# A change to a kernel

A Trainium2 kernel in raw Bass. Each change is traced through the code before it is run; then its result is given, and at the end why.

## The inputs

From the reference program:

~~~python
kernel_name = 'mk_xattn_ffn_d1_seqx_r4_7fadb3'
~~~

The reference program's inputs, by name, type and shape:

~~~text
x: float32 [4, 512, 512]
ctx_2048: float32 [4, 512, 512]
itok_BxS_0_1023: int32 [4, 512]
L0_xattn_W_kvc: float32 [512, 128]
L0_xattn_W_dq: float32 [512, 192]
L0_xattn_W_uq: float32 [192, 2048]
L0_xattn_W_qr: float32 [192, 1024]
L0_xattn_W_uk: float32 [128, 2048]
L0_xattn_W_kr: float32 [128, 64]
L0_xattn_W_uv: float32 [128, 2048]
L0_xattn_W_o: float32 [2048, 512]
L0_ffn_gate_w: float32 [2048, 512]
L0_ffn_gate_b: float32 [2048]
L0_ffn_val_w: float32 [2048, 512]
L0_ffn_val_b: float32 [2048]
L0_ffn_out_w: float32 [512, 2048]
L0_ffn_out_b: float32 [512]
~~~

## The kernel

This version passes the check below. Parts that the changes do not touch are left out, as marked.

~~~python
from contextlib import ExitStack
import numpy as np
import concourse.bass as bass
from concourse import mybir
ALU = mybir.AluOpType
ACT = mybir.ActivationFunctionType
AX = mybir.AxisListType
F32 = mybir.dt.float32
BF16 = mybir.dt.bfloat16
F16 = mybir.dt.float16
I32 = mybir.dt.int32
U32 = mybir.dt.uint32
P = 128
BATCH, LQ, LK, DM = 4, 512, 512, 512
H, HD, ROPE, KVC, QC = 16, 128, 64, 128, 192
# ... lines 16 to 20 left out
SCALE = float(1.0 / np.sqrt(HD + ROPE).astype(np.float32))
# ... lines 22 to 24 left out
TOK = BATCH * LQ
T = TOK // P
KD = DM // P
NG = 4
# ... lines 29 to 35 stand in the diff
WC = WCOL // WCH
def wait(eng, sem, value):
    if not (isinstance(value, int) and value <= 0):
        eng.wait_ge(sem, value)
def build(nc, x, ctxT, itok, itokT, cs, cosn, sinn, wkvc, wdq, uqT, ukT, uvT, wo, qr, kr, gate, val, outw,
# ... lines 41 to 43 left out
    with ctx:
# ... lines 45 to 48 left out
        bank = [ctx.enter_context(nc.psum_tensor(f"bank{n}", [P, 512], F32)) for n in range(8)]
        ps_s = bank[0:2]
        ps_pt, ps_ol = bank[2:4]
# ... lines 52 to 59 stand in the diff
        kv_cT = sb("kv_cT", [P, TOK])
        kropeT = sb("kropeT", [P, TOK])
# ... lines 62 to 64 left out
        ones = sb("ones", [P, P])
# ... lines 66 to 75 left out
        key_c = early[:, 64:80]
        rank = early[:, 80:96]
        val_c = early[:, 96:112].bitcast(F16).rearrange("p (t n) -> p t n", n=2)
        bad = early[:, 128:192].rearrange("p (n t) -> p n t", n=4)
        seg_s = sb("seg_s", [P, T])
# ... lines 81 to 93 left out
        xf = x_all[:, :, :].rearrange("p t n -> p (t n)")
        seg_r = xf[:, 0:2048].bitcast(I32)
# ... lines 96 to 101 stand in the diff
        wo_sb = ternf[:, 0:8192].rearrange("p (h n) -> p h n", h=H)
        ukT_sb = ternf[:, 8192:10240].rearrange("p (h n) -> p h n", h=H)
        uvT_sb = ternf[:, 10240:12288].rearrange("p (h n) -> p h n", h=H)
# ... lines 105 to 108 left out
        uqT_sb = stage[:, :, :].rearrange("p m c -> p (m c)").rearrange("p (h n) -> p h n", h=H)
        vof = sb("vo", [P, H * DM])[:, :]
        vo = vof.bitcast(F16).rearrange("p (h s n) -> p h s n", h=H, s=2)
# ... lines 112 to 116 left out
        stf = stage[:, :, :].rearrange("p m c -> p (m c)")
# ... lines 118 to 125 left out
        uqk2l = ph[:, 6144:7168].rearrange("p (h n) -> p h n", h=H // 2)
        qr1 = ph[:, 7168:9216].rearrange("p (s h n) -> p s h n", s=2, h=H // 2)
        qr2h = ph[:, 9216:10240].rearrange("p (h n) -> p h n", h=H // 2)
# ... lines 129 to 134 left out
        wdq_sb = sb("wdq_sb", [P, KD, 256])
# ... lines 136 to 138 left out
        qcs = sb("qcs", [P, 3, 2, P], F16)
        csT = sb("csT", [P, 2, P])
        cs_sb = sb("cs_sb", [P, 2 * P])
        win = sb("win", [P, 4 * LK])
        qr_in = win[:, LK:4 * LK]
        ol_few = sb("ol_few", [P, 2, P])
        sums = sb("sums", [P, 110])
        ssq = sums[:, 0:80].rearrange("p (s n c) -> p s n c", s=2, n=5)
        ssum = sums[:, 80:90].rearrange("p (s n) -> p s n", s=2)
        bound = sums[:, 90:100].rearrange("p (s n) -> p s n", s=2)
        bexp = sums[:, 100:105].bitcast(I32)
        up = sb("up", [P, 5])
        inv = sums[:, 105:110]
        undo = sb("undo", [P, 3])
        def key_windows(W):
            KB, HU = NARROW if W == 1 else P, GH // W
# ... lines 155 to 172 left out
        kr_sb = ql[1]
        qrt = [sb(f"qrt{n}", [P, GH // 2, P]) for n in range(2)]
        tA = sb("tA", [P, GH // 2, P])
        sel = tA
        tB = sb("tB", [P, GH // 2, P])
        pr_all = sb("pr_all", [P, 2, 512])
        pr = [pr_all[:, n, :] for n in range(2)]
        cosn_sb, sinn_sb = pr
# ... lines 181 to 183 left out
        nm4 = [sb(f"nm{n}", [P, GH]) for n in range(2)]
        psplit = sb("psplit", [P, 2, 512], F16)
        pt_sb = sb("pt_sb", [P, 512])
# ... lines 187 to 198 stand in the diff
            xnT_ready qc_ready p_ready qr_ready rstd_ready sums_done w_round tern_done
            asum_red gam_ps gam_a
# ... lines 201 to 206 left out
        S = {n: sem(n) for n in names}
        block = ctx.enter_context(nc.Block())
        @block.sync
# ... lines 210 to 231 stand in the diff
                for m, w in enumerate((gate, val, outw)):
                    sp.dma_start(stage[:, m, :], w[bass.ds(c, 1)].rearrange("o p n -> (o p) n")).then_inc(S["st_ld"], 16)
            sp.wait_ge(S["uqk_ps"], NG)
            pieces(0)
            with sp.Fori(1, WCH) as i:
                sp.wait_ge(S["sums_done"], NM * i)
                pieces(i)
            sp.wait_ge(S["sums_done"], NM * WCH)
# ... lines 240 to 251 left out
            sp.wait_ge(S["ql_done"], T * NG)
            sp.wait_ge(S["qr_done"], T * NG)
            sp.dma_start(ob_sb, out_b.partition_broadcast(P)).then_inc(S["bias_ld"], 16)
        @block.tensor
        def _(pe):
            def latent_keys(b):
                pe.wait_ge(S[f"ctx_ld{b}"], 16)
                wait(pe, S["kv_ev"], b - 1)
                for k in range(KD):
# ... lines 261 to 286 stand in the diff
                                     start=True, stop=True)
                    mm = nc.tensor.matmul(b[half:half + 64, j * P:(j + 1) * P], uqT_sb[:, h, P:QC], ukT_sb[:, h, :],
                                          start=True, stop=True)
                mm.then_inc(S["uqk_ps"], 1)
            def turn_x(i):
                wait(pe, S["kv_ready"], i)
                pe.wait_ge(S["xn_ready"], i + 1)
                for k in range(KD):
                    mm = nc.tensor.transpose(ps_prep[:, k * P:(k + 1) * P], xn[:, k * P:(k + 1) * P], identf[:, :])
                mm.then_inc(S["xt_done"], 1)
            def latent_q(i):
                pe.wait_ge(S["xnT_ready"], i + 1)
                pe.wait_ge(S["cs_ld"], (i + 1) * 16)
                for j in range(2):
                    for k in range(KD):
                        nc.tensor.matmul(ps_prep[:, j * P:(j + 1) * P], wdq_sb[:, k, j * P:(j + 1) * P], xnT[:, k, :],
                                         start=(k == 0), stop=(k == KD - 1))
# ... lines 304 to 339 stand in the diff
                mask = mask4[:, 0:KW]
                scores_read = S["exp_done" if W == 1 else "sub_done"]
                def turn_keys(i):
                    pe.wait_ge(S["qc_ready"], i + 1)
                    for w in range(W):
                        mm = nc.tensor.transpose(ps_prep[0:KB, w * P:(w + 1) * P], kwin[:, w * KB:(w + 1) * KB], identf[:, :])
                    mm.then_inc(S["kt_done"], 1)
                def project(i, g):
# ... lines 348 to 350 left out
                    for j in range(GH):
                        h = g * GH + j
                        o = ps_qa[:, j * P:(j + 1) * P]
# ... lines 354 to 360 stand in the diff
                        c = g * GH // 2 + j
                        o = ps_qb[:, j * P:(j + 1) * P]
# ... lines 363 to 365 left out
                        mm = nc.tensor.matmul(o, qr2l[:, c % 4, :], qcs[:, 1 + c // 4, 0, :], start=False, stop=True)
                    mm.then_inc(S["qr_done"], 1)
# ... lines 368 to 404 left out
                def out_proj(U, i, u, ended=None):
# ... lines 406 to 408 left out
                    for j in range(HU):
                        h = u * HU + j
                        for w, q in ((0, 0), (0, 1), (1, 0)):
                            mm = nc.tensor.matmul(ps_out[:, :], ol[u % 2][:, q, j, :], vo[:, h, w, :],
                                                  start=(h + w + q == 0), stop=(h == H - 1 and w == 1))
                    mm.then_inc(ended or S["op_done"], 1)
                def tile(i, first=False, last=False):
# ... lines 416 to 421 stand in the diff
                            turn_keys(i)
                        if u % W == 0:
                            if g < NG - 1:
# ... lines 425 to 432 left out
                        if not (first and u == 0):
                            mix(U - 1, i if u else i - 1)
                        if not (first and u <= 1):
# ... lines 436 to 446 stand in the diff
                pe.wait_ge(S["asum_red"], 1)
                pe.wait_ge(S["qc_ready"], WCH + 1)
                nc.tensor.matmul(ps_prep[:, 0:NM], ones[:, :], asum1[:, :], start=True, stop=True).then_inc(S["gam_ps"], 1)
# ... lines 450 to 528 left out
        def _(act):
            def xT_out(i):
                act.wait_ge(S["xt_done"], i + 1)
                wait(act, S["qc_done"], i)
                nc.scalar.copy(xnT[:, :, :], ps_prep[:, :].rearrange("p (k n) -> p k n", k=KD)).then_inc(S["xnT_ready"], 1)
            def q_out(i):
# ... lines 535 to 542 left out
                nc.scalar.activation(csT[:, :, :], ps_prep[:, 2 * P:4 * P].rearrange("p (k n) -> p k n", k=2),
                                     ACT.Identity, scale=undo[:, 2:3]).then_inc(S["qc_hi"], 1)
            count = [0]
            def square(src, side, n, columns=None):
                for c in columns or range(0, src.shape[1], 1024):
                    w = min(1024, src.shape[1] - c)
                    nc.scalar.activation(psplit[:, :, :].rearrange("p s n -> p (s n)")[:, 0:w], src[:, c:c + w], ACT.Square,
                                         accum_out=ssq[:, side, n, c // 1024:c // 1024 + 1]).then_inc(S["squared"], 1)
                    count[0] += 1
                    act.wait_ge(S["squared"], count[0])
# ... lines 553 to 576 stand in the diff
                    ins = nc.scalar.activation(uqk2h[to:to + 64, g * GH:(g + 1) * GH, :],
# ... lines 578 to 606 stand in the diff
                nm, sm = ([r[:, 0:HU] for r in rs] for rs in (nm4, sm4))
                def keys_out(i):
                    act.wait_ge(S["kt_done"], i + 1)
                    wait(act, S["pv_done"], i * NU)
                    nc.scalar.activation(kvwin[:, 0, :, :], ps_prep[0:KB, 0:W * P].rearrange("p (w n) -> p w n", w=W),
                                         ACT.Identity, scale=up[0:KB, 4:5]).then_inc(S["kv_hi"], 1)
# ... lines 613 to 640 left out
                def tile(i, first=False, last=False, sums=False, terns=False):
                    for u in range(NU):
# ... lines 643 to 645 left out
                        if W == 1:
                            act.wait_ge(S["nm_done"], U + 1)
                            wait(act, S["p_split"], U - 1)
                            for j in range(HU):
                                ins = nc.scalar.activation(pr[u % 2][:, j * KW:(j + 1) * KW], ps_s[u % 2][:, j * KW:(j + 1) * KW], ACT.Exp,
                                                           scale=SCALE, bias=nm[u % 2][:, j:j + 1], accum_out=sm[u % 2][:, j:j + 1])
                            ins.then_inc(S["exp_done"], 1)
                        else:
                            act.wait_ge(S["sub_done"], U + 1)
                            nc.scalar.activation(pr[u % 2], pr[u % 2], ACT.Exp, scale=SCALE).then_inc(S["exp_done"], 1)
                        if u % W == 0:
# ... lines 657 to 659 left out
                                ql_out(i + 1, 0)
                            if g == 2 and not last:
# ... lines 662 to 667 stand in the diff
                            round_w(i, g)
                        if u % W == 0 and g < NM and sums:
                            if g == 0:
                                act.wait_ge(S["st_ld"], (i + 1) * 16 * NM)
                            nc.scalar.activation(stage[:, g, :], stage[:, g, :], ACT.Abs,
                                                 accum_out=asum[:, g, bass.ds(i, 1)]).then_inc(S["sums_done"], 1)
# ... lines 674 to 676 left out
                        if not (first and u == 0):
                            ol_high(U - 1, (u - 1) % 2)
                        if u == W and not last:
# ... lines 680 to 688 stand in the diff
                act.wait_ge(S["bias_step"], 1)
# ... lines 690 to 746 left out
        def _(pool):
# ... lines 748 to 765 left out
            nc.gpsimd.memset(ssq[:, :, :, :], 0.0).then_inc(S["pool_const"], 1)
            pool.wait_ge(S["pool_const"], 7)
            nc.gpsimd.memset(ssq[:, 1, 2:5, 0:1], 1.0 / P).then_inc(S["pool_const"], 1)
            pool.wait_ge(S["pool_const"], 8)
            nc.gpsimd.memset(ssq[:, 1, 3, 0:1], float(DM) / P)
            nc.gpsimd.memset(qcs[:, :, :, :], 0.0).then_inc(S["zeros"], 1)
            nc.gpsimd.memset(sxs[:, :, :], 0.0)
# ... lines 773 to 779 stand in the diff
                pool.wait_ge(S["cs_idx"], i + 1)
                nc.gpsimd.tensor_tensor(carry_p[:, :], mhalf[:, :], mhalf[:, :], ALU.add)
                nc.gpsimd.indirect_dma_start(cs_sb[:, :], None, cs, bass.IndirectOffsetOnAxis(ap=idx_cs[:, :].bitcast(U32), axis=0)) \
                    .then_inc(S["cs_ld"], 16)
# ... lines 784 to 796 stand in the diff
                rc = [r[:, 0:HU] for r in rc4]
                def rope_add(i, g):
                    G = i * NG + g
                    pool.wait_ge(S["rope_ab"], G + 1)
                    wait(pool, S["sc_done"], (G - 1) * W)
                    nc.gpsimd.tensor_tensor(qrt[g % 2][:, :, :], tA[:, :, :], tB[:, :, :], ALU.add).then_inc(S["qr_ready"], 1)
# ... lines 803 to 838 left out
                nc.gpsimd.tensor_copy(idx_y[:, :], idx[:, bass.ds(t, 1)]).then_inc(S["y_idx"], 1)
# ... lines 840 to 883 left out
        def _(dve):
# ... lines 885 to 895 left out
            def stepped(ins):
                ins.then_inc(S["sort_step"], 1)
                step[0] += 1
                dve.wait_ge(S["sort_step"], step[0])
            stepped(nc.vector.tensor_scalar(val_c[:, :, 1], seg_i[:, :], -1.0, float(LK + LOOKBACK), ALU.max, ALU.min))
            stepped(nc.vector.scalar_tensor_tensor(out=key_c[:, :], in0=val_c[:, :, 1], scalar=float(LQ), in1=lpos_i[:, :],
                                                   op0=ALU.mult, op1=ALU.add))
            stepped(nc.vector.tensor_scalar(key_r, seg_r, -1.0, float(LK + LOOKBACK), ALU.max, ALU.min))
            stepped(nc.vector.scalar_tensor_tensor(out=key_r.rearrange("p (b n) -> p b n", b=BATCH),
# ... lines 905 to 937 stand in the diff
                scale_step[0] += 1
                dve.wait_ge(S["scale_step"], scale_step[0])
            def scales(n, columns):
# ... lines 941 to 955 stand in the diff
            stepped(nc.vector.tensor_scalar(base[:, :], base[:, :], float(LK - NARROW), None, ALU.min))
            nc.vector.tensor_scalar(bad[:, 0, :], least, 0.0, None, ALU.is_lt)
# ... lines 958 to 968 left out
            def low(dst, src, n, high, rows=slice(0, P)):
                return nc.vector.scalar_tensor_tensor(out=dst, in0=src, scalar=up[rows, n:n + 1], in1=high,
                                                      op0=ALU.mult, op1=ALU.subtract)
            def stats(i, bn, aggr, veps):
                nc.vector.bn_stats(st6[:, :], x_all[:, bass.ds(i, 1), :].rearrange("p o n -> p (o n)")).then_inc(bn, 1)
                dve.wait_ge(bn, i + 1)
                nc.vector.memset(carry[:, :], 0.0)
                nc.vector.bn_aggr(mv[:, :], st6[:, :]).then_inc(aggr, 1)
                dve.wait_ge(aggr, i + 1)
                nc.vector.tensor_scalar(ve[:, :], mv[:, 1:2], EPS, None, ALU.add).then_inc(veps, 1)
            def norm(i, rs, done):
                dve.wait_ge(rs, i + 1)
                nc.vector.tensor_scalar(xn[:, :], x_all[:, bass.ds(i, 1), :].rearrange("p o n -> p (o n)"),
                                        mv[:, 0:1], rstd[:, :], ALU.subtract, ALU.mult).then_inc(done, 1)
            def q_low(i):
                dve.wait_ge(S["qc_hi"], i + 1)
# ... lines 985 to 1027 stand in the diff
                mask, maskt = mask4[:, 0:KW], maskt4[:, 0:KW]
                mx, sm, rc, nm = ([r[:, 0:HU] for r in rs] for rs in (mx4, sm4, rc4, nm4))
# ... lines 1030 to 1033 left out
                def windows(i, off):
                    wait(dve, S["sc_done"], i * NU)
# ... lines 1036 to 1068 left out
                def tile(i, first=False, last=False):
                    for u in range(NU):
# ... lines 1071 to 1098 left out
                        if W > 1:
                            nc.vector.tensor_reduce(sm[u % 2][:, :], p3, AX.X, ALU.add).then_inc(S["sum_done"], 1)
                            dve.wait_ge(S["sum_done"], U + 1)
                        nc.vector.reciprocal(rc[u % 2][:, :], sm[u % 2][:, :]).then_inc(S["rec_done"], 1)
                        if u % W == 0 and W > 1:
                            if g < NG - 1:
                                rope_mul(i, g + 1)
# ... lines 1106 to 1112 stand in the diff
                        if last and u in (0, 2):
                            stats(u // 2, S["bn2"], S["aggr2"], S["veps2"])
# ... lines 1115 to 1119 left out
                        if u == 1 and not first:
                            add_out(i - 1, S["op_done"], i * NU)
                        if u % W == 0 and g == 2 and not last:
# ... lines 1123 to 1133 stand in the diff
                dve.wait_ge(S["sums_done"], NM * WCH)
                nc.vector.tensor_reduce(asum1[:, :], asum[:, :, :], AX.X, ALU.add).then_inc(S["asum_red"], 1)
                dve.wait_ge(S["gam_ps"], 1)
                nc.vector.tensor_scalar(gam[:, :], ps_prep[:, 0:NM], 1.0 / (DM * HID), 1e-5, ALU.mult, ALU.max).then_inc(S["gam_a"], 1)
                dve.wait_ge(S["gam_a"], 1)
                stepb = [0]
                def stepped_b(ins):
                    ins.then_inc(S["bias_step"], 1)
# ... lines 1142 to 1256 left out
    half = ROPE // 2
    inv = (np.float32(1.0) / np.float32(10000.0) ** (np.arange(half, dtype=np.float32) / np.float32(half))).astype(np.float32)
# ... lines 1259 to 1261 left out
    cosn = np.concatenate([cos.T] * 4, axis=0)
    sinn = np.concatenate([-sin.T, -sin.T, sin.T, sin.T], axis=0)
# ... lines 1264 to 1298 left out
~~~

## The check

Each version is built for the chip and then run in the instruction-level simulator with its race detector on. The run must end, and the outputs must be finite and agree with the reference within bounds. A version can fail by a data race, a semaphore race, a deadlock, NaN or inf, wrong values, a read of memory that it has not written, or a refusal by the build. The simulator fills memory that was never written with NaN and refuses most reads of bytes that still belong to an earlier tile.

## Change 1, to the kernel above

~~~diff
--- before.py
+++ after.py
@@ -29,7 +29,7 @@
 GH = H // NG
 FC = 4
 FK = HID // P
-SCALE_STEPS = 7
+SCALE_STEPS = (6, 14, 21)
 NM = 3
 WCOL = DM * HID // P
 WCH = 8
@@ -52,8 +52,9 @@
         ps_qa, ps_qb = bank[4:6]
         ps_out, ps_prep = bank[6:8]
         kv_bank = (ps_s[0], ps_qa)
-        uqk_banks = ((ps_qa, ps_qb), (ps_s[0], ps_s[1]))
-        vo_banks = (ps_s[0], ps_s[1], ps_pt, ps_out)
+        uqk_banks = ((ps_qa, ps_qb), (ps_s[0], ps_qb), (ps_pt, ps_out), (ps_ol, ps_out))
+        vo_banks = (ps_s[1], ps_pt, ps_out)
+        kr_banks = ((ps_qb, ps_s[1]), (ps_pt, ps_out))
         ps_g, ps_v, ps_tr = (ps_qa, ps_s[0]), (ps_qb, ps_s[1]), (ps_pt, ps_ol)
         ps_o, ps_xt = bank[6:8]
         x_all = sb("x_all", [P, T, DM])
@@ -96,6 +97,7 @@
         key_r = xf[:, 2048:4096]
         onehot = xf[:, 4096:6144].bitcast(F16).rearrange("p (b t n) -> p b t n", b=2, t=4)
         sort_junk = xf[:, 6144:6656]
+        square_junk = xf[:, 7168:7680].bitcast(F16)
         lrow_i = xf[:, 6656:7168].bitcast(I32)
         tern = sb("tern", [P, NM, WCOL], BF16)
         ternf = tern[:, :, :].rearrange("p m c -> p (m c)").bitcast(F32)
@@ -187,12 +189,13 @@
         ptT = pt_sb[:, :].bitcast(F16)
         maskt4 = sb("maskt", [P, LK], BF16)
         y_sb = pt_sb[:, :]
+        kr_part = (pt_sb[:, :], win[:, 0:LK])
         small = sb("small", [P, 14 + FC])
         gx, sx, dx, mh, dh, sh, so, sxr, warm = (small[:, n:n + 1] for n in range(9))
         sgv, mh4 = small[:, 12:14], small[:, 14:14 + FC]
-        names = """const_ld seg_ld ctx_ld0 ctx_ld1 ctx_ld2 ctx_ld3 kvw_ld uw_ld vow_ld x0_ld x_ld qw_ld cs_ld st_ld bias_ld stored
+        names = """const_ld seg_ld ctx_ld0 ctx_ld1 ctx_ld2 ctx_ld3 kvw_ld uk_ld uq_ld uv_ld wo_ld0 wo_ld1 wo_ld2 wo_ld3 x0_ld x1_ld x_ld wdq_ld qr_ld cs_ld st_ld bias_ld stored
             pool_const zeros sort_step onehot_ready perm_ps idx_ready seg_ready edge_ps
-            flag_ready cs_idx y_idx kv_ps kv_ev kr_ps kr_mul kr_ready uqk_ps uqk_ev vo_ps vo_ev
+            flag_ready rank_done cs_idx y_idx kv_ps kv_ev kr_ps kr_mul kr_ready uqk_ps uqk_ev vo_ps vo_ev
             sc_done pt_done pv_done ql_done qr_done op_done xt_done qc_done kt_done
             max_done sub_done sum_done rec_done ol_ready rope_ab out_added win_copied mask_parts
             win_ready bn_done aggr_done veps_done xn_ready exp_done pt_ready ql_ready kv_ready
@@ -210,22 +213,24 @@
         def _(sp):
             sp.dma_start(seg_i[:, :], itokT).then_inc(S["seg_ld"], 16)
             sp.dma_start(seg_r, itok.partition_broadcast(P)).then_inc(S["seg_ld"], 16)
-            sp.dma_start(pr_all[:, 0, :], cosn).then_inc(S["const_ld"], 16)
-            sp.dma_start(pr_all[:, 1, :], sinn).then_inc(S["const_ld"], 16)
             sp.dma_start(wkvc_sb[:, :, :], wkvc.rearrange("(k p) n -> p k n", p=P)).then_inc(S["kvw_ld"], 16)
             sp.dma_start(kr_sb[:, 0:2, :], kr).then_inc(S["kvw_ld"], 16)
             def context(b):
                 sp.dma_start(ctx_sb[:, b, :, :], ctxT[b].rearrange("(k p) n -> p k n", p=P)).then_inc(S[f"ctx_ld{b}"], 16)
             context(0)
             context(1)
-            sp.dma_start(uqT_sb, uqT.rearrange("(h p) n -> p h n", p=P)).then_inc(S["uw_ld"], 16)
-            sp.dma_start(ukT_sb, ukT.rearrange("(h p) n -> p h n", p=P)).then_inc(S["uw_ld"], 16)
+            sp.dma_start(pr_all[:, 0, :], cosn).then_inc(S["const_ld"], 16)
+            sp.dma_start(pr_all[:, 1, :], sinn).then_inc(S["const_ld"], 16)
             context(2)
-            sp.dma_start(wdq_sb[:, :, :], wdq.rearrange("(k p) n -> p k n", p=P)).then_inc(S["qw_ld"], 16)
-            sp.dma_start(qr_in[:, :], qr).then_inc(S["qw_ld"], 16)
             context(3)
-            sp.dma_start(uvT_sb, uvT.rearrange("(h p) n -> p h n", p=P)).then_inc(S["vow_ld"], 16)
-            sp.dma_start(wo_sb, wo.rearrange("(h p) n -> p h n", p=P)).then_inc(S["vow_ld"], 16)
+            sp.dma_start(uvT_sb, uvT.rearrange("(h p) n -> p h n", p=P)).then_inc(S["uv_ld"], 16)
+            for r in range(4):
+                heads = slice(4 * r, 4 * r + 4)
+                sp.dma_start(wo_sb[:, heads, :], wo.rearrange("(h p) n -> p h n", p=P)[:, heads, :]).then_inc(S[f"wo_ld{r}"], 16)
+            sp.dma_start(wdq_sb[:, :, :], wdq.rearrange("(k p) n -> p k n", p=P)).then_inc(S["wdq_ld"], 16)
+            sp.dma_start(qr_in[:, :], qr).then_inc(S["qr_ld"], 16)
+            sp.dma_start(ukT_sb, ukT.rearrange("(h p) n -> p h n", p=P)).then_inc(S["uk_ld"], 16)
+            sp.dma_start(uqT_sb, uqT.rearrange("(h p) n -> p h n", p=P)).then_inc(S["uq_ld"], 16)
             sp.dma_start(b_sb[:, 0, :], gate_b.rearrange("(p n) -> p n", p=P)).then_inc(S["b_ld"], 16)
             sp.dma_start(b_sb[:, 1, :], val_b.rearrange("(p n) -> p n", p=P)).then_inc(S["b_ld"], 16)
             def pieces(c):
@@ -261,26 +266,23 @@
                     mm = nc.tensor.matmul(kv_bank[b % 2][:, :], wkvc_sb[:, k, :], ctx_sb[:, b, k, :],
                                           start=(k == 0), stop=(k == KD - 1))
                 mm.then_inc(S["kv_ps"], 1)
-            pe.wait_ge(S["kvw_ld"], 32)
-            latent_keys(0)
-            for b in range(BATCH):
-                if b < BATCH - 1:
-                    latent_keys(b + 1)
+            def sorted_rows(b):
                 pe.wait_ge(S["onehot_ready"], 4 * (b + 1))
                 for r in range(4):
                     for q in range(4):
                         mm = nc.tensor.matmul(ps_ol[:, 2 * (4 * b + r):2 * (4 * b + r) + 2], onehot[:, b % 2, q, r * P:(r + 1) * P],
                                               val_c[:, 4 * b + q, :], start=(q == 0), stop=(q == 3))
                 mm.then_inc(S["perm_ps"], 1)
+            def rotary_keys(b):
                 pe.wait_ge(S["kv_ev"], b + 1)
-                wait(pe, S["kr_mul"], 2 * b)
-                nc.tensor.matmul(ps_s[1][:, :], kr_sb[:, 0, :], kv_cT[:, b * LK:(b + 1) * LK], start=True, stop=True)
-                nc.tensor.matmul(ps_pt[:, :], kr_sb[:, 1, :], kv_cT[:, b * LK:(b + 1) * LK],
-                                 start=True, stop=True).then_inc(S["kr_ps"], 1)
+                wait(pe, S["kr_mul"], 2 * (b - 1))
+                for n in range(2):
+                    mm = nc.tensor.matmul(kr_banks[b % 2][n][:, :], kr_sb[:, n, :], kv_cT[:, b * LK:(b + 1) * LK],
+                                          start=True, stop=True)
+                mm.then_inc(S["kr_ps"], 1)
             def query_product(g):
-                wait(pe, S["uqk_ev"], 2 * (g - 1))
-                a, b = uqk_banks[g % 2]
-                half = 64 * (g // 2)
+                a, b = uqk_banks[g]
+                half = 64 * (g % 2)
                 for j in range(GH):
                     h = g * GH + j
                     nc.tensor.matmul(a[:, j * P:(j + 1) * P], uqT_sb[:, h, 0:P], ukT_sb[:, h, :],
@@ -304,36 +306,58 @@
                 nc.tensor.transpose(ps_prep[:, 2 * P:3 * P], cs_sb[:, 0:P], identf[:, :])
                 nc.tensor.transpose(ps_prep[:, 3 * P:4 * P], cs_sb[:, P:2 * P], identf[:, :]).then_inc(S["qc_done"], 1)
             def totals(n, columns):
-                wait(pe, S["scale_step"], n)
                 pe.wait_ge(S["sum_step"], n + 1)
-                nc.tensor.matmul(ps_out[:, 0:2 * (columns.stop - columns.start)], ones[:, :], ssum[:, :, columns],
+                nc.tensor.matmul(ps_ol[:, 256 + 16 * n:256 + 16 * n + 2 * (columns.stop - columns.start)], ones[:, :], ssum[:, :, columns],
                                  start=True, stop=True).then_inc(S["tot_ps"], 1)
-            pe.wait_ge(S["zeros"], 1)
-            pe.wait_ge(S["uw_ld"], 32)
+            def edges():
+                pe.wait_ge(S["pool_const"], 6)
+                pe.wait_ge(S["seg_ready"], 1)
+                pe.wait_ge(S["idx_ready"], 1)
+                for n in range(2):
+                    mm = nc.tensor.matmul(ps_ol[:, 32 + n * T:32 + (n + 1) * T], sel[:, n, :], seg_s[:, :], start=True, stop=True)
+                mm.then_inc(S["edge_ps"], 1)
+            def output_products(heads):
+                for h in heads:
+                    pe.wait_ge(S[f"wo_ld{h // 4}"], 16)
+                    wait(pe, S["vo_ev"], h - 2)
+                    nc.tensor.matmul(vo_banks[h % 3][:, :], uvT_sb[:, h, :], wo_sb[:, h, :],
+                                     start=True, stop=True).then_inc(S["vo_ps"], 1)
+            pe.wait_ge(S["kvw_ld"], 32)
+            latent_keys(0)
+            latent_keys(1)
+            sorted_rows(0)
+            sorted_rows(1)
+            latent_keys(2)
+            sorted_rows(2)
+            sorted_rows(3)
+            rotary_keys(0)
+            edges()
+            rotary_keys(1)
+            latent_keys(3)
+            rotary_keys(2)
+            turn_x(0)
+            rotary_keys(3)
+            totals(0, slice(0, 1))
+            pe.wait_ge(S["uv_ld"], 16)
+            pe.wait_ge(S["kr_mul"], 2 * BATCH)
+            output_products(range(0, 5))
+            pe.wait_ge(S["wdq_ld"], 16)
+            latent_q(0)
+            totals(1, slice(2, 5))
+            output_products(range(5, 7))
+            pe.wait_ge(S["uk_ld"], 16)
+            pe.wait_ge(S["uq_ld"], 16)
             query_product(0)
-            totals(0, slice(1, 5))
-            pe.wait_ge(S["pool_const"], 6)
-            pe.wait_ge(S["seg_ready"], 1)
-            pe.wait_ge(S["idx_ready"], 1)
-            for n in range(2):
-                mm = nc.tensor.matmul(ps_ol[:, 32 + n * T:32 + (n + 1) * T], sel[:, n, :], seg_s[:, :], start=True, stop=True)
-            mm.then_inc(S["edge_ps"], 1)
-            pe.wait_ge(S["kr_mul"], 2 * BATCH)
+            output_products(range(7, 9))
             query_product(1)
+            output_products(range(9, 10))
+            totals(2, slice(1, 2))
+            output_products(range(10, H))
+            pe.wait_ge(S["vo_ev"], H)
             query_product(2)
-            turn_x(0)
+            pe.wait_ge(S["flag_ready"], 1)
+            pe.wait_ge(S["scale_step"], SCALE_STEPS[1] + 1)
             query_product(3)
-            pe.wait_ge(S["qw_ld"], 32)
-            latent_q(0)
-            totals(1, slice(0, 1))
-            def output_products(heads):
-                pe.wait_ge(S["vow_ld"], 32)
-                pe.wait_ge(S["uqk_ev"], 2 * NG)
-                pe.wait_ge(S["scale_step"], SCALE_STEPS + 1)
-                for h in heads:
-                    wait(pe, S["vo_ev"], h - 3)
-                    nc.tensor.matmul(vo_banks[h % 4][:, :], uvT_sb[:, h, :], wo_sb[:, h, :],
-                                     start=True, stop=True).then_inc(S["vo_ps"], 1)
             def phase1(W):
                 NU, HU = NG * W, GH // W
                 KB, KW, kwin, krz, kvwin, ol = key_windows(W)
@@ -354,7 +378,7 @@
                         for w, q in ((0, 0), (0, 1), (1, 0)):
                             nc.tensor.matmul(o, uqk1[:, w, h, :], qcs[:, 0, q, :], start=(w + q == 0), stop=False)
                         nc.tensor.matmul(o, uqk2h[:, h, :], qcs[:, 1, 1, :], start=False, stop=False)
-                        mm = nc.tensor.matmul(o, uqk2l[:, h % 8, :], qcs[:, 1 + h // 8, 0, :], start=False, stop=True)
+                        mm = nc.tensor.matmul(o, uqk2l[:, g // 2 * GH + j, :], qcs[:, 1 + g % 2, 0, :], start=False, stop=True)
                     mm.then_inc(S["ql_done"], 1)
                     wait(pe, S["rope_ab"], G)
                     for j in range(GH // 2):
@@ -416,6 +440,8 @@
                     for u in range(NU):
                         U, g = i * NU + u, u // W
                         scores(i, u)
+                        if first and u == 1:
+                            pe.wait_ge(S["uqk_ev"], 2 * NG)
                         if not (first and u == 0):
                             turn_probs(U - 1)
                         if u == 0:
@@ -436,11 +462,9 @@
                             out_proj(U - 2, i if u > 1 else i - 1, (u - 2) % NU)
                         if u == W and not last:
                             turn_x(i + 1)
-                output_products(range(0, H // 2))
                 pe.wait_ge(S["qr_parts"], 1)
+                pe.wait_ge(S["uqk_ev"], 4)
                 project(0, 0)
-                output_products(range(H // 2, H))
-                pe.wait_ge(S["vo_ev"], H)
                 tile(0, first=True)
                 with pe.Fori(1, WCH) as i:
                     tile(i)
@@ -553,24 +577,24 @@
             def keys_copy(b):
                 act.wait_ge(S["kv_ps"], b + 1)
                 nc.scalar.copy(kv_cT[:, b * LK:(b + 1) * LK], kv_bank[b % 2][:, :]).then_inc(S["kv_ev"], 1)
-            keys_copy(0)
-            keys_copy(1)
-            act.wait_ge(S["zeros"], 1)
-            act.wait_ge(S["uw_ld"], 32)
-            square(stf, 0, 1)
-            square(ternf[:, 8192:10240], 1, 1)
-            keys_copy(2)
-            act.wait_ge(S["qw_ld"], 32)
-            square(qr_in[:, :], 0, 2)
-            square(wdq_sb[:, :, :].rearrange("p k n -> p (k n)"), 0, 3)
-            keys_copy(3)
-            act.wait_ge(S["kv_ev"], BATCH)
-            square(kv_cT[:, :], 0, 4)
-            act.wait_ge(S["scale_step"], SCALE_STEPS)
-            for g in range(NG):
+            ranked = [0]
+            def ranks(b):
+                for q in range(1, 4):
+                    t = 4 * b + q
+                    if ranked[0] > 1:
+                        act.wait_ge(S["rank_done"], ranked[0] - 1)
+                    nc.scalar.activation(psplit[:, ranked[0] % 2, :], key_r[:, b * LQ:(b + 1) * LQ], ACT.Sign, bias=key_c[:, t:t + 1],
+                                         scale=-1.0, accum_out=rank[:, t:t + 1]).then_inc(S["rank_done"], 1)
+                    ranked[0] += 1
+            def output_products_high(heads):
+                for h in heads:
+                    act.wait_ge(S["vo_ps"], h + 1)
+                    nc.scalar.activation(vo[:, h, 0, :], vo_banks[h % 3][:, :],
+                                         ACT.Identity, scale=up[:, 0:1]).then_inc(S["vo_hi"], 1)
+            def query_product_high(g):
                 act.wait_ge(S["uqk_ps"], g + 1)
-                half = 64 * (g // 2)
-                a, b = uqk_banks[g % 2]
+                half = 64 * (g % 2)
+                a, b = uqk_banks[g]
                 nc.scalar.activation(uqk1[:, 0, g * GH:(g + 1) * GH, :], a[:, :].rearrange("p (h n) -> p h n", h=GH),
                                      ACT.Identity, scale=up[:, 1:2])
                 for to in (0, 64):
@@ -578,29 +602,63 @@
                                                b[half:half + 64, :].rearrange("p (h n) -> p h n", h=GH),
                                                ACT.Identity, scale=up[half:half + 64, 1:2])
                 ins.then_inc(S["uqk_hi"], 1)
-                if g == 1:
-                    act.wait_ge(S["vow_ld"], 32)
-                    square(ternf[:, 10240:12288], 0, 0)
-                    square(ternf[:, 0:8192], 1, 0, (0, 1024))
-                if g == 2:
-                    xT_out(0)
-                    square(ternf[:, 0:8192], 1, 0, (2048,))
-            square(ternf[:, 0:8192], 1, 0, (3072,))
+            uv_in, wo_in, uk_in = ternf[:, 10240:12288], ternf[:, 0:8192], ternf[:, 8192:10240]
+            wdq_in = wdq_sb[:, :, :].rearrange("p k n -> p (k n)")
+            act.wait_ge(S["sort_step"], 4)
+            ranks(0)
+            ranks(1)
+            keys_copy(0)
+            ranks(2)
+            keys_copy(1)
+            ranks(3)
+            act.wait_ge(S["rank_done"], 3 * BATCH)
+            act.wait_ge(S["zeros"], 1)
+            act.wait_ge(S["uv_ld"], 16)
+            square(uv_in, 0, 0)
+            keys_copy(2)
+            act.wait_ge(S["wo_ld0"], 16)
+            square(wo_in, 1, 0, (0,))
+            act.wait_ge(S["kv_ev"], 2)
+            square(kv_cT[:, :], 0, 4, (0,))
+            act.wait_ge(S["wo_ld1"], 16)
+            square(wo_in, 1, 0, (2048,))
+            keys_copy(3)
+            act.wait_ge(S["wo_ld2"], 16)
+            square(wo_in, 1, 0, (4096,))
+            act.wait_ge(S["kv_ev"], BATCH)
+            square(kv_cT[:, :], 0, 4, (1024,))
+            act.wait_ge(S["wo_ld3"], 16)
+            square(wo_in, 1, 0, (6144,))
+            xT_out(0)
+            act.wait_ge(S["scale_step"], SCALE_STEPS[0])
+            act.wait_ge(S["kv_ps"], BATCH)
+            output_products_high(range(0, 1))
+            act.wait_ge(S["wdq_ld"], 16)
+            square(wdq_in, 0, 3)
+            output_products_high(range(1, 2))
+            act.wait_ge(S["qr_ld"], 16)
+            square(qr_in[:, :], 0, 2, (0,))
+            output_products_high(range(2, 3))
+            square(qr_in[:, :], 0, 2, (1024,))
+            output_products_high(range(3, 4))
+            act.wait_ge(S["uk_ld"], 16)
+            square(uk_in, 1, 1, (0,))
+            output_products_high(range(4, 5))
+            square(uk_in, 1, 1, (1024,))
+            output_products_high(range(5, 6))
+            act.wait_ge(S["scale_step"], SCALE_STEPS[1])
             q_out(0)
-            nc.scalar.activation(qr1[:, 0, :, :], qr_in[:, 0:1024].rearrange("p (h n) -> p h n", n=P), ACT.Identity, scale=up[:, 2:3])
-            for at in (0, 64):
-                for to in (0, 64):
-                    c = at // 16
-                    ins = nc.scalar.activation(qr2h[to:to + 64, c:c + 4, :], qr_in[at:at + 64, 1024:1536].rearrange("p (h n) -> p h n", n=P),
-                                               ACT.Identity, scale=up[at:at + 64, 2:3])
-            ins.then_inc(S["qr_hi"], 1)
-            def output_products_high(heads):
-                act.wait_ge(S["scale_step"], 2 * SCALE_STEPS)
-                act.wait_ge(S["kv_ps"], BATCH)
-                for h in heads:
-                    act.wait_ge(S["vo_ps"], h + 1)
-                    nc.scalar.activation(vo[:, h, 0, :], vo_banks[h % 4][:, :],
-                                         ACT.Identity, scale=up[:, 0:1]).then_inc(S["vo_hi"], 1)
+            output_products_high(range(6, 7))
+            act.wait_ge(S["uq_ld"], 16)
+            square(stf, 0, 1, (0,))
+            output_products_high(range(7, 8))
+            square(stf, 0, 1, (1024,))
+            output_products_high(range(8, 13))
+            act.wait_ge(S["scale_step"], SCALE_STEPS[2])
+            query_product_high(0)
+            output_products_high(range(13, 15))
+            query_product_high(1)
+            output_products_high(range(15, H))
             def phase1(W):
                 NU, HU = NG * W, GH // W
                 KB, KW, _, _, kvwin, ol = key_windows(W)
@@ -662,6 +720,9 @@
                                 q_out(i + 1)
                             if g == 2 and last:
                                 xqT_out(0)
+                        if first and u == 0:
+                            query_product_high(2)
+                            query_product_high(3)
                         if last and u == NU - 1:
                             nc.scalar.activation(warm, mhalf[:, :], ACT.Silu)
                         if u % W == 0 and g < NM and terns:
@@ -680,9 +741,7 @@
                             xT_out(i + 1)
                         if u % W == 0 and g < NM and terns:
                             sign_w(i, g)
-                output_products_high(range(0, H // 2))
                 ql_out(0, 0)
-                output_products_high(range(H // 2, H))
                 tile(0, first=True, sums=True)
                 with act.Fori(1, WCH) as i:
                     tile(i, sums=True)
@@ -773,7 +832,7 @@
             nc.gpsimd.memset(brow[:, :, :], 0.0).then_inc(S["brow_zero"], 1)
             def gather_x(t):
                 nc.gpsimd.indirect_dma_start(x_all[:, t, :], None, x, bass.IndirectOffsetOnAxis(ap=idx[:, t:t + 1].bitcast(U32), axis=0)) \
-                    .then_inc(S["x_ld" if t else "x0_ld"], 16)
+                    .then_inc(S[("x0_ld", "x1_ld")[t] if t < 2 else "x_ld"], 16)
             def gather_cs(i):
                 wait(pool, S["qc_done"], i)
                 nc.gpsimd.tensor_copy(idx_cs[:, :], idx_b[:, bass.ds(i, 1)]).then_inc(S["cs_idx"], 1)
@@ -784,13 +843,31 @@
             def inv_std(i, veps, done):
                 pool.wait_ge(veps, i + 1)
                 nc.gpsimd.tensor_tensor(rstd[:, :], ve[:, :], mhalf[:, :], ALU.pow).then_inc(done, 1)
+            def rotary_keys_sum(b):
+                kb = slice(b * LK, (b + 1) * LK)
+                pool.wait_ge(S["kr_mul"], 2 * b + 2)
+                nc.gpsimd.tensor_tensor(kropeT[:, kb], kropeT[:, kb], kr_part[b % 2], ALU.add).then_inc(S["kr_ready"], 1)
+            def rotary_weights_high():
+                pool.wait_ge(S["scale_step"], SCALE_STEPS[1])
+                nc.gpsimd.tensor_scalar(qr1[:, 0, :, :], qr_in[:, 0:1024].rearrange("p (h n) -> p h n", n=P), up[:, 2:3], None,
+                                        ALU.mult).then_inc(S["qr_hi"], 1)
+                for k, (at, to) in enumerate(((0, 0), (64, 64), (0, 64), (64, 0))):
+                    c = at // 16
+                    pool.wait_ge(S["qr_hi"], k + 1)
+                    nc.gpsimd.tensor_scalar(qr2h[to:to + 64, c:c + 4, :], qr_in[at:at + 64, 1024:1536].rearrange("p (h n) -> p h n", n=P),
+                                            up[at:at + 64, 2:3], None, ALU.mult).then_inc(S["qr_hi"], 1)
+                pool.wait_ge(S["qr_hi"], 5)
             pool.wait_ge(S["idx_ready"], 1)
             gather_x(0)
             gather_cs(0)
-            for t in range(1, T):
+            rotary_keys_sum(0)
+            gather_x(1)
+            inv_std(0, S["veps_done"], S["rstd_ready"])
+            for b in range(1, BATCH):
+                rotary_keys_sum(b)
+            rotary_weights_high()
+            for t in range(2, T):
                 gather_x(t)
-                if t == T // 2:
-                    inv_std(0, S["veps_done"], S["rstd_ready"])
             def phase1(W):
                 NU, HU = NG * W, GH // W
                 KW = key_windows(W)[1]
@@ -905,33 +982,33 @@
                                                    in0=key_r.rearrange("p (b n) -> p b n", b=BATCH), scalar=float(LQ),
                                                    in1=lrow_i.unsqueeze(1).to_broadcast([P, BATCH, LQ]),
                                                    op0=ALU.mult, op1=ALU.add))
-            dve.wait_ge(S["const_ld"], 32)
+            for b in range(BATCH):
+                t = 4 * b
+                stepped(nc.vector.tensor_scalar(sort_junk, key_r[:, b * LQ:(b + 1) * LQ], key_c[:, t:t + 1], None,
+                                                ALU.is_lt, ALU.add, accum_out=rank[:, t:t + 1]))
             def sort_batch(b):
-                for q in range(4):
-                    t = 4 * b + q
-                    stepped(nc.vector.tensor_scalar(sort_junk, key_r[:, b * LQ:(b + 1) * LQ], key_c[:, t:t + 1], None,
-                                                    ALU.is_lt, ALU.add, accum_out=rank[:, t:t + 1]))
+                signs = rank[:, 4 * b + 1:4 * b + 4]
+                dve.wait_ge(S["rank_done"], 3 * (b + 1))
+                stepped(nc.vector.tensor_scalar(signs, signs, 0.5, 0.5 * (LQ - 1), ALU.mult, ALU.add))
                 wait(dve, S["perm_ps"], b - 1)
                 for q in range(4):
                     nc.vector.tensor_scalar(onehot[:, b % 2, q, :], iota[:, :], rank[:, 4 * b + q:4 * b + q + 1], None,
                                             ALU.is_equal).then_inc(S["onehot_ready"], 1)
-            sort_batch(0)
-            for b in range(BATCH):
-                if b < BATCH - 1:
-                    sort_batch(b + 1)
+            def rotary_keys(b):
                 kb = slice(b * LK, (b + 1) * LK)
                 dve.wait_ge(S["kr_ps"], b + 1)
-                nc.vector.tensor_tensor(kropeT[:, kb], ps_s[1][:, :], cosn_sb, ALU.mult).then_inc(S["kr_mul"], 1)
-                wait(dve, S["kr_ready"], b)
-                nc.vector.tensor_tensor(pt_sb[:, :], ps_pt[:, :], sinn_sb, ALU.mult).then_inc(S["kr_mul"], 1)
-                dve.wait_ge(S["kr_mul"], 2 * b + 2)
-                nc.vector.tensor_tensor(kropeT[:, kb], kropeT[:, kb], pt_sb[:, :], ALU.add).then_inc(S["kr_ready"], 1)
-            dve.wait_ge(S["kr_ready"], BATCH)
+                nc.vector.tensor_tensor(kropeT[:, kb], kr_banks[b % 2][0][:, :], cosn_sb, ALU.mult).then_inc(S["kr_mul"], 1)
+                wait(dve, S["kr_ready"], b - 1)
+                nc.vector.tensor_tensor(kr_part[b % 2], kr_banks[b % 2][1][:, :], sinn_sb, ALU.mult).then_inc(S["kr_mul"], 1)
+            for b in range(BATCH):
+                sort_batch(b)
             dve.wait_ge(S["perm_ps"], BATCH)
             perm = ps_ol[:, 0:2 * T].rearrange("p (t n) -> p t n", n=2)
             nc.vector.tensor_copy(seg_s[:, :], perm[:, :, 1]).then_inc(S["seg_ready"], 1)
             nc.vector.tensor_copy(idx[:, :], perm[:, :, 0])
             nc.vector.tensor_tensor(idx_b[:, :], perm[:, :, 0], bpos[:, :], ALU.subtract).then_inc(S["idx_ready"], 1)
+            dve.wait_ge(S["const_ld"], 32)
+            rotary_keys(0)
             scale_step = [0]
             def stepped_s(ins):
                 ins.then_inc(S["scale_step"], 1)
@@ -941,15 +1018,12 @@
                 a = columns
                 nc.vector.tensor_reduce(ssum[:, :, a], ssq[:, :, a, :], AX.X, ALU.add).then_inc(S["sum_step"], 1)
                 dve.wait_ge(S["tot_ps"], n + 1)
-                stepped_s(nc.vector.tensor_copy(bound[:, :, a], ps_out[:, 0:2 * (a.stop - a.start)].rearrange("p (s n) -> p s n", s=2)))
+                stepped_s(nc.vector.tensor_copy(bound[:, :, a], ps_ol[:, 256 + 16 * n:256 + 16 * n + 2 * (a.stop - a.start)].rearrange("p (s n) -> p s n", s=2)))
                 stepped_s(nc.vector.tensor_tensor(bound[:, 0, a], bound[:, 0, a], bound[:, 1, a], ALU.mult))
                 stepped_s(nc.vector.tensor_scalar(bound[:, 0, a], bound[:, 0, a], 1e-30, None, ALU.max))
                 stepped_s(nc.vector.tensor_scalar(bexp[:, a], bound[:, 0, a].bitcast(I32), 24, None, ALU.logical_shift_right))
                 stepped_s(nc.vector.tensor_scalar(up[:, a].bitcast(I32), bexp[:, a], -float(1 << 23), 204.0 * (1 << 23), ALU.mult, ALU.add))
                 stepped_s(nc.vector.tensor_scalar(inv[:, a].bitcast(I32), bexp[:, a], float(1 << 23), 50.0 * (1 << 23), ALU.mult, ALU.add))
-            dve.wait_ge(S["squared"], 3 + 2 + 2 + 1 + 2)
-            scales(0, slice(1, 5))
-            stepped_s(nc.vector.tensor_tensor(undo[:, 1:3], inv[:, 1:3], inv[:, 3:4].to_broadcast([P, 2]), ALU.mult))
             dve.wait_ge(S["edge_ps"], 1)
             least, most = ps_ol[:, 2 * T:3 * T], ps_ol[:, 3 * T:4 * T]
             stepped(nc.vector.tensor_scalar(base[:, :], least, -float(LOOKBACK), 0.0, ALU.add, ALU.max))
@@ -985,43 +1059,71 @@
                 low(qcs[:, 0, 1, :], ps_prep[:, 0:P], 3, qcs[:, 0, 0, :])
                 ins = low(qcs[64:P, 1, 1, :], ps_prep[64:P, P:2 * P], 3, qcs[64:P, 2, 0, :], slice(64, P))
                 ins.then_inc(S["qc_ready"], 1)
-            def square_half(n):
-                dve.wait_ge(S["vow_ld"], 32)
-                nc.vector.scalar_tensor_tensor(out=ptT, in0=ternf[:, n * 1024:(n + 1) * 1024], scalar=1.0,
-                                               in1=ternf[:, n * 1024:(n + 1) * 1024], op0=ALU.mult, op1=ALU.mult,
-                                               accum_out=ssq[:, 1, 0, n:n + 1]).then_inc(S["squared_too"], 1)
-                dve.wait_ge(S["squared_too"], n - 3)
-            for g in range(NG):
+            def square_part(src, side, n, c, junk):
+                nc.vector.scalar_tensor_tensor(out=junk, in0=src[:, 1024 * c:1024 * c + 1024], scalar=1.0,
+                                               in1=src[:, 1024 * c:1024 * c + 1024], op0=ALU.mult, op1=ALU.mult,
+                                               accum_out=ssq[:, side, n, c:c + 1]).then_inc(S["squared_too"], 1)
+                squared[0] += 1
+                dve.wait_ge(S["squared_too"], squared[0])
+            def output_products_low(heads):
+                for h in heads:
+                    dve.wait_ge(S["vo_hi"], h + 1)
+                    low(vo[:, h, 1, :], vo_banks[h % 3][:, :], 0, vo[:, h, 0, :]).then_inc(S["vo_ev"], 1)
+            def query_product_low(g):
                 dve.wait_ge(S["uqk_hi"], g + 1)
-                rows, hs = slice(64 * (g // 2), 64 * (g // 2) + 64), slice((g % 2) * GH, (g % 2 + 1) * GH)
-                a, b = uqk_banks[g % 2]
+                rows, hs = slice(64 * (g % 2), 64 * (g % 2) + 64), slice(g // 2 * GH, (g // 2 + 1) * GH)
+                a, b = uqk_banks[g]
                 low(uqk1[:, 1, g * GH:(g + 1) * GH, :], a[:, :].rearrange("p (h n) -> p h n", h=GH), 1,
                     uqk1[:, 0, g * GH:(g + 1) * GH, :]).then_inc(S["uqk_ev"], 1)
                 low(uqk2l[rows, hs, :], b[rows, :].rearrange("p (h n) -> p h n", h=GH), 1,
                     uqk2h[rows, g * GH:(g + 1) * GH, :], rows).then_inc(S["uqk_ev"], 1)
-                if g == 1:
-                    dve.wait_ge(S["x0_ld"], 16)
-                    stats(0, S["bn_done"], S["aggr_done"], S["veps_done"])
-                    square_half(4)
-                    norm(0, S["rstd_ready"], S["xn_ready"])
-                    square_half(5)
-                    square_half(6)
-                if g == 2:
-                    square_half(7)
+            squared = [0]
+            wo_in = ternf[:, 0:8192]
+            dve.wait_ge(S["zeros"], 1)
+            dve.wait_ge(S["x0_ld"], 16)
+            stats(0, S["bn_done"], S["aggr_done"], S["veps_done"])
+            dve.wait_ge(S["wo_ld0"], 16)
+            square_part(wo_in, 1, 0, 1, square_junk)
+            norm(0, S["rstd_ready"], S["xn_ready"])
+            rotary_keys(1)
+            dve.wait_ge(S["wo_ld1"], 16)
+            square_part(wo_in, 1, 0, 3, square_junk)
+            dve.wait_ge(S["wo_ld2"], 16)
+            square_part(wo_in, 1, 0, 5, square_junk)
+            rotary_keys(2)
+            dve.wait_ge(S["wo_ld3"], 16)
+            square_part(wo_in, 1, 0, 7, square_junk)
+            dve.wait_ge(S["squared"], 2 + 4 + 2)
+            scales(0, slice(0, 1))
+            rotary_keys(3)
+            output_products_low(range(0, 4))
+            dve.wait_ge(S["squared"], 2 + 4 + 2 + 1 + 2)
+            scales(1, slice(2, 5))
+            stepped_s(nc.vector.tensor_tensor(undo[:, 0:1], inv[:, 0:1], inv[:, 4:5], ALU.mult))
+            stepped_s(nc.vector.tensor_tensor(undo[:, 2:3], inv[:, 2:3], inv[:, 3:4], ALU.mult))
+            output_products_low(range(4, 6))
             q_low(0)
-            dve.wait_ge(S["squared"], 10 + 2 + 4)
-            scales(1, slice(0, 1))
-            stepped_s(nc.vector.tensor_tensor(undo[:, 0:1], inv[:, 0:1], inv[:, 4:5], ALU.mult))
+            output_products_low(range(6, 8))
+            dve.wait_ge(S["kr_ready"], BATCH)
+            dve.wait_ge(S["uq_ld"], 16)
+            square_part(stf, 0, 1, 2, ptT)
+            output_products_low(range(8, 9))
+            dve.wait_ge(S["squared"], 2 + 4 + 2 + 1 + 2 + 2 + 2)
+            scales(2, slice(1, 2))
+            stepped_s(nc.vector.tensor_tensor(undo[:, 1:2], inv[:, 1:2], inv[:, 3:4], ALU.mult))
+            output_products_low(range(9, 11))
             dve.wait_ge(S["qr_hi"], 1)
             low(qr1[:, 1, :, :], qr_in[:, 0:1024].rearrange("p (h n) -> p h n", n=P), 2, qr1[:, 0, :, :])
+            output_products_low(range(11, 13))
+            dve.wait_ge(S["qr_hi"], 5)
             for at in (0, 64):
                 rows, c = slice(at, at + 64), at // 16
                 ins = low(qr2l[rows, :, :], qr_in[rows, 1024:1536].rearrange("p (h n) -> p h n", n=P), 2, qr2h[rows, c:c + 4, :], rows)
             ins.then_inc(S["qr_parts"], 1)
-            def output_products_low(heads):
-                for h in heads:
-                    dve.wait_ge(S["vo_hi"], h + 1)
-                    low(vo[:, h, 1, :], vo_banks[h % 4][:, :], 0, vo[:, h, 0, :]).then_inc(S["vo_ev"], 1)
+            query_product_low(0)
+            output_products_low(range(13, 15))
+            query_product_low(1)
+            output_products_low(range(15, H))
             def phase1(W):
                 NU, HU = NG * W, GH // W
                 KB, KW, kwin, krz, kvwin, ol = key_windows(W)
@@ -1106,7 +1208,11 @@
                             elif not last:
                                 rope_mul(i + 1, 0)
                         if u == 0 and first:
-                            dve.wait_ge(S["x_ld"], 16 * (T - 1))
+                            query_product_low(2)
+                            query_product_low(3)
+                            dve.wait_ge(S["x1_ld"], 16)
+                        if u == NU - 1 and first:
+                            dve.wait_ge(S["x_ld"], 16 * (T - 2))
                         if u == 0 and not last:
                             wait(dve, S["xt_done"], i + 1)
                             stats(i + 1, S["bn_done"], S["aggr_done"], S["veps_done"])
@@ -1123,11 +1229,8 @@
                             q_low(i + 1)
                         if u % W == 0 and g == 2 and last:
                             scale_x(0)
-                output_products_low(range(0, H // 2))
                 rope_mul(0, 0)
-                dve.wait_ge(S["zeros"], 1)
                 windows(0, first_key(0))
-                output_products_low(range(H // 2, H))
                 tile(0, first=True)
                 with dve.Fori(1, WCH) as i:
                     tile(i)
~~~

### Trace

1. Hunks in order.
- Constants: `SCALE_STEPS` becomes (6, 14, 21).
- Banks: four `uqk_banks` pairs, three `vo_banks`, new `kr_banks`.
- Buffers: `square_junk` at xf 7168:7680; `kr_part` in `pt_sb` and `win[:, 0:LK]`.
- Semaphores: loads split by tensor; `rank_done` and `x1_ld` are new.
- SP: loads reordered, `wo` in four parts.
- PE: setup reordered into functions; totals go to `ps_ol` columns 256 onward; `uqk2l` and `qcs` are indexed by g//2 and g%2; a `uqk_ev` wait in tile 0.
- ACT: Sign ranks, squares interleaved with output products, query products 2 and 3 inside tile 0.
- Pool: rotary sum, high parts of qr, later gathers.
- DVE: one rank in four, setup reordered, `x_ld` waited for at NU-1.

2. Do Sign sums give the same rank? ACT computes sign(key_c - key_r) over 512 keys. With distinct keys the own entry gives 0, so the sum is less - greater, and less + greater = 511. DVE forms 0.5*sum + 0.5*511 = less. Keys are val*512 plus position, so they are distinct within a batch and small enough for fp32. ACT starts at `sort_step` 4, the fourth printed stepped operation, which makes `key_r`. Junk slots: trip r=2 waits for `rank_done` 1, which frees slot 0; trip 11 waits for 10. DVE waits for 3, 6, 9, 12 before scaling, and ACT waits for 12 before `square` reuses `psplit`.

3. One-hot and permutation: buffer b%2 is rewritten after `perm_ps` b-1, so b=2 needs 1 and b=3 needs 2. PE issues the sorts in order, and `latent_keys(2)` between them needs, beside its `ctx_ld2` load, only `kv_ev` 1, which ACT gives after ranks 0 and 1. There is no cycle here.

4. Rotary banks. b=0 uses qb/s1, b=1 pt/out, b=2 qb/s1 after `kr_mul` 2, b=3 pt/out after 4. `latent_keys` stays on s0/qa. DVE rewrites `kr_part[b % 2]` after `kr_ready` b-1: b=2 after 1, b=3 after 2. Pool waits for `kr_mul` 2b+2 and is now the sole incrementer of `kr_ready`. `ptT` is next used as junk after `kr_ready` 4. Both parts are written before Pool reads them.

5. Could `turn_x(0)` block? It needs `norm(0)`, which needs Pool's `inv_std(0)`, behind `kr_mul` 2 but no later `kr_mul`. DVE does `rotary_keys(0)` before that, and PE gives `kr_ps` 1 before turning. DVE's later `rotary_keys(2)` needs `kr_ps` 3, issued before `turn_x`. No block.

6. Counts. `squared`: uv 2, wo 4, kv_cT 2 = 8; wdq 1 and qr 2 give 11; uk 2 and stf 2 give 15. These equal the three DVE waits. ACT does wo pieces 0, 2, 4, 6 and DVE 1, 3, 5, 7; stf 0, 1 on ACT and 2 on DVE cover 3072 columns. `scale_step`: 6, then 6+2 = 14, then 6+1 = 21, as the constants say. `up` column 0 is ready at 6, columns 2 to 4 at 14, column 1 at 21, and each consumer waits for its own.

7. `ps_ol` holds perm 0:32, edges 32:64, totals from 256. Can `start=True` spoil them? The Trainium skill's PSUM page says it clears bits of the bank, not data; no group is open at that moment. Is there a collision with DVE's reads? Edges wait for `idx_ready`; each total waits for `sum_step` n+1, raised by DVE after its earlier reads. `query_product(3)` overwrites the bank after `flag_ready` and `scale_step` 15, which is exactly the third totals copy.

8. Output products, three banks: h waits for `vo_ev` h-2, so h=3 needs eviction of 0, h=15 of 12. The first also wait for `kr_mul` 8. Deadlock trace: PE does 0 to 4 with `vo_ev` 2 needed; DVE does low 0 to 3, then scales(1), whose squares precede ACT's high(3). PE gives totals(1), then 5, 6 (need 4). ACT high(5) then `scale_step` 14. h=7, 8 need 6, and DVE low(4,5) gives 6. h=9 needs 7; low(6,7) gives 8; totals(2) follows. h=11 needs 9, from low(8), issued before scales(2). ACT's high 8 to 12 precede its wait for 21, and DVE needs only `vo_hi` 9 before scales(2). The tail 13 to 15 alternates in the same order on ACT and DVE.

9. Query-product halves. g=0 and g=1 share `ps_qb`, g=2 and g=3 share `ps_out`, in partitions 0:64 and 64:128. ACT may read g=1's half while DVE reads g=0's. Is that a bank conflict? The PSUM page says different quadrants of a bank may be accessed together, and the halves share no quadrant. PE writes g=1 before totals(2), so before ACT reads g=0; PE writes g=3 before project(0,0), so before ACT reads g=2.

10. `uqk2l` indices: writer rows 64*(g%2), slots g//2*GH; reader slot g//2*GH+j with `qcs[:, 1 + g % 2, 0]`. The contraction crosses both halves, so g=0 also reads the rows written for g=1. `pe.wait_ge(S["uqk_ev"], 4)` covers both. Groups 2 and 3 are projected at earliest at u=1, after `uqk_ev` 8. That wait also precedes `turn_probs(0)` into `ps_pt`; scores in u=0 and u=1 use s0, s1, free since `uqk_ev` 4 and `vo_ev` 16. ACT and DVE do products 2 and 3 within u=0, which needs only PE's u=0 work. Hidden lines 657 to 659 and 425 to 432 are not guessed at.

11. Pool's qr parts: SBUF only, `up` ready at 14, `qr_ld` ordered through ACT's squares. (0,64) and (64,0) move between partition halves; inputs come from DMA or DVE, not from another Q7 core, and destinations are disjoint. The Trainium skill does not say whether Pool may start input and output at different partitions, so a small risk of refusal stays. DVE waits for 1 and 5.

12. x region: `gather_x(0)` and (1) overwrite `seg_r`, whose reads are stepped. Tiles 2 to 15 follow `scale_step` 14, so `key_r`, `onehot` and `square_junk` (tile 14) are done with. Fourteen gathers match 16*(T-2); stats(1) waits for `x1_ld`, and stats(2) comes in tile 1 after the full wait. `stage` is reloaded after `uqk_ps` 4, behind `scale_step` 15, so after every stf square.

13. Nothing found breaks. The riskiest new access is project(0,0) reading `uqk2l` rows of the neighbouring group, closed by `uqk_ev` 4; next are the shared banks by halves and Pool's cross-half scalings. Hidden aliases of `early` and `ph` leave some doubt. The forecast is a pass.

Verdict before the run: it passes the check (chance of passing: 77 in 100).

### Result

The version failed with a data race.

~~~text
RaceCondition: Serialization hazard (Pool instruction with Q7 core 4 reading SBUF partitions 64-79 then Pool instruction with Q7 core 0 reading SBUF partitions 64-79): the earlier instruction completes at semaphore $115 >= 16 and engine Pool has only waited for $115 >= 0 when the current instruction issues; two Q7 cores both reading, or both writing, the same 16 SBUF partitions at the same time can corrupt data and hang the Pool engine (seen on trn2 hardware). Make the Pool engine wait for the earlier instruction's completion before it issues the current one.
Earlier instruction:
I-7070 :  PL DMACopy out=[dt.float32@x_all_set+512:[[8192, 128], [1, 512]]] in=[dt.float32@in_x_set:[[512, 2048], [1, 512]], dt.uint32@idx_set+1:[[16, 128], [1, 1]], R[Pool_last_index_7068]] queue=qPoolDynamic mode=Copy oob_is_err=True cce_op=AluOpType.bypass single_packet=False ant_dge_precooked=False  update:S[x1_ld]+=16
Current instruction:
I-7084 :  PL TensorScalarPtr wait:S[qr_hi]>=2 out=[dt.float16@projw_set+697856:[[10752, 64], [1, 512]]] in=[dt.float32@win_set+132608:[[2048, 64], [1, 512]], dt.float32@up_set+322:[[5, 64], [1, 1]]] op0=AluOpType.mult reverse0=False op1=AluOpType.bypass reverse1=False apply_transpose=False is_tensor_scalar_addr=False is_scalar_tensor_tensor=False is_tensor_tensor_scan=False negate_second_output=False  update:S[qr_hi]++1
~~~

## Trying a fix

The earlier instruction is `gather_x(1)`: core 4 reads its indices from `idx` partitions 64-79. It completes at `x1_ld` (semaphore 115) 16, but Pool has waited for 0. The current one is `k == 1` in `rotary_weights_high`, with input rows from 64. A Pool compute instruction counts its cores from the operand's start partition, so core 0 reads partitions 64-79. `qr_hi` >= 2 covers compute instructions, not the asynchronous gather. The change moved these scalings to Pool and only DVE waits for `x1_ld`, in tile 0. Pool must wait for 16 before the half-partition scalings. `gather_x(0)` is ordered through `veps_done`, `gather_cs(0)` through PE's `cs_ld` wait, `tot_ps` 2 and `scale_step` 14. The gathers from 2 follow `qr_hi` 5. No second slip is printed, so one wait at the function's head suffices.

~~~diff
--- before.py
+++ after.py
@@ -850,4 +850,5 @@
             def rotary_weights_high():
                 pool.wait_ge(S["scale_step"], SCALE_STEPS[1])
+                pool.wait_ge(S["x1_ld"], 16)
                 nc.gpsimd.tensor_scalar(qr1[:, 0, :, :], qr_in[:, 0:1024].rearrange("p (h n) -> p h n", n=P), up[:, 2:3], None,
                                         ALU.mult).then_inc(S["qr_hi"], 1)
~~~

`x1_ld` receives exactly one increment of 16, from a gather already issued by Pool, so the new wait neither deadlocks nor counts another transfer. It orders the index read before every scaling that starts at partition 64. The scalings already wait for each other, and `qr_hi` 5 guards the later gathers. The remaining risk is a second fault hidden behind this one, such as an unseen alias or a cross-half Pool write. Chance of passing: 77 in 100.

The patched version passed the check.

The run confirms that ordering `gather_x(1)` before the scalings clears the message; the patched version was not run on a chip. It cures the fault and keeps every part of the change. It gives up the gather's overlap with all five scalings, although `qr1` and the `(0, 0)` trip start at partition 0. "Pool must wait for 16" is too strong: calling `gather_x(1)` after `rotary_weights_high()` would also separate them, untested.

## Why change 1 failed

The deciding rule comes from the message: two Q7 cores must not both read, or both write, the same 16 SBUF partitions at once, whichever bytes they touch. The hazard is real on trn2: by the message, an overlap can corrupt data and hang the Pool engine. Before change 1, ACT made these parts, so no Q7 core served them.

The trace in hindsight. Step 11 went wrong. It argued that "inputs come from DMA or DVE, not from another Q7 core, and destinations are disjoint". That tests only for data passed between cores. It assumed that different bytes make Pool instructions independent, and never asked which core serves a partition or which Pool instruction was still in flight. Its doubt about different start partitions concerned a refusal, and the reported trip starts both operands at 64.

The printed code showed the hazard: `gather_x(1)` stands before `rotary_weights_high()`, Pool has no `x1_ld` wait in the printed lines, and `at` and `to` take the value 64. The `pool.wait_ge(S["qr_hi"], k + 1)` between trips with disjoint destinations was a hint that Pool neighbours need ordering for another reason.

Step 12 counted the gathers but looked only at their destination bytes and consumers. Step 13's forecast of a pass rested on step 11 and was wrong with it. The recounted numbers hold: `squared` at 8, 11 and 15, and `scale_step` at 6, 14 and 21.

To carry over. When a change adds, moves or reorders Pool work and some operand starts above partition 0, map each Q7 core to its partitions. Look for two Pool instructions, gathers included, in which different cores both read, or both write, the same 16 partitions, while Pool has not waited, directly or through another engine, for the earlier one to complete before it issues the later one. Disjoint bytes do not close that check.
